# A change to a kernel

A Trainium2 kernel in raw Bass. Each change is traced through the code before it is run; then its result is given, and at the end why.

## The inputs

The reference program's inputs, by name, type and shape:

~~~text
x: float32 [3125, 256]
src: int32 [50000]
dst: int32 [50000]
edge_type_200: int32 [50000]
edge_type_8: int32 [50000]
L0_gnn_W1: float32 [256, 256]
L0_gnn_b1: float32 [256]
L0_gnn_W2: float32 [256, 256]
L0_gnn_b2: float32 [256]
L0_gnn_W3: float32 [256, 256]
L0_gnn_b3: float32 [256]
L1_gnn_weight: float32 [8, 256, 256]
L1_gnn_gamma: float32 [256]
L1_gnn_beta: float32 [256]
L2_gnn_W0_self: float32 [256, 256]
L2_gnn_W0_neigh: float32 [256, 256]
L2_gnn_b0: float32 [256]
L2_gnn_W1_self: float32 [256, 256]
L2_gnn_W1_neigh: float32 [256, 256]
L2_gnn_b1: float32 [256]
L2_gnn_W2_self: float32 [256, 256]
L2_gnn_W2_neigh: float32 [256, 256]
L2_gnn_b2: float32 [256]
L3_gnn_rel_emb: float32 [200, 256]
L3_gnn_weight_neighbor: float32 [256, 256]
L3_gnn_a: float32 [768, 1]
L3_gnn_W3: float32 [768, 768]
L3_gnn_loop_weight: float32 [256, 256]
L3_gnn_evolve_loop_weight: float32 [256, 256]
~~~

## The kernel

This version passes the check below. Parts that the changes do not touch are left out, as marked.

~~~python
import concourse.bass as bass
from concourse import mybir
from contextlib import ExitStack
F32 = mybir.dt.float32
BF16 = mybir.dt.bfloat16
F16 = mybir.dt.float16
I16 = mybir.dt.int16
I32 = mybir.dt.int32
ALU = mybir.AluOpType
ACT = mybir.ActivationFunctionType
AX = mybir.AxisListType
P = 128
N = 3125
D = 256
E = 50000
NT = -(-N // P)
# ... lines 17 to 29 left out
UN = 5
# ... lines 31 to 33 left out
        self.sem = ctx.enter_context(nc.semaphore(name))
# ... lines 35 to 38 left out
    def inc(self, ins, times=1):
# ... lines 40 to 48 left out
def edge_memory(nc, ctx, c, part):
# ... lines 50 to 62 left out
    c.xs = sb("xs", [P, UN, D])
# ... lines 64 to 66 left out
    c.bias = sb("bias", [P, 3, D])
# ... lines 68 to 79 left out
def allocate(nc, ctx, c):
    def sb(name, shape, dt=F32):
        return ctx.enter_context(nc.sbuf_tensor(name, shape, dt))
    def sem(name):
        return Count(ctx, nc, name)
# ... lines 85 to 92 left out
    c.ident = sb("ident", [P, P])
    c.ones = sb("ones", [P, P])
# ... lines 95 to 98 left out
    c.psum = [ctx.enter_context(nc.psum_tensor(f"bank{k}", [P, 512], F32)) for k in range(8)]
# ... lines 100 to 103 left out
    c.s_store = sem("stored")
# ... lines 105 to 109 left out
    c.s_scaled = sem("tile_scaled")
    c.s_tr = sem("tile_transposed")
    c.s_xt = sem("tile_xt_ready")
    c.s_lin = sem("tile_product_done")
    c.s_out = sem("tile_out_ready")
    c.s_odd = sem("odd_banks_out")
    c.s_slot = [sem(f"slot_stored{k}") for k in range(UN)]
    c.s_cols = sem("columns_staged")
    c.s_by = sem("scores_read_off")
    c.s_alpha = sem("alpha_ready")
    c.s_score = sem("scores_ready")
    c.s_rel = sem("relation_steps")
# ... lines 122 to 127 stand in the diff
    c.s_post = sem("tile_sum_ready")
    c.s_row = [sem(f"tile_loaded{k}") for k in range(2)]
    c.s_sent = [sem(f"tile_sent{k}") for k in range(2)]
    c.s_split = sem("groups_split")
    c.s_keep = sem("counts_kept")
    c.s_back = [sem(f"counts_loaded{k}") for k in range(NT // UN)]
    c.s_round = sem("counts_rounded")
# ... lines 135 to 138 left out
    c.planes = nc.dram_tensor("visit_planes", [6, P, NIP], F32, kind="Internal").ap()
    c.counts = nc.dram_tensor("count_matrix", [NT // UN, P, NT, UN * P], F16, kind="Internal").ap()
    c.rests = nc.dram_tensor("count_rests", [NT, P, NT * P], F16, kind="Internal").ap()
    c.xbuf = nc.dram_tensor("layer_input", [NT * P, D], F32, kind="Internal").ap()
    c.hbuf = [nc.dram_tensor(f"hidden{k}", [NT * P, D], F32, kind="Internal").ap() for k in range(2)]
    c.rec = nc.dram_tensor("edge_records", [EP, 4], I32, kind="Internal").ap()
    c.rtab = nc.dram_tensor("relation_table", [NT * P * NREL, D], F32, kind="Internal").ap()
    c.ltab = nc.dram_tensor("scored_table", [NT * P, D + 4], F32, kind="Internal").ap()
    c.tab = nc.dram_tensor("row_table", [NT * P, D], F32, kind="Internal").ap()
def phase_constants_and_planes(nc, c, p):
# ... lines 149 to 151 left out
    with nc.Block() as block:
        @block.gpsimd
        def _(pool):
# ... lines 155 to 163 left out
            ch.inc(nc.gpsimd.memset(c.ones[:, :], 1.0))
# ... lines 165 to 178 left out
        def _(dve):
# ... lines 180 to 182 left out
            ch.inc(v.tensor_scalar(c.ident[:, :], c.lane[:, :], p.part_no[:, 0:1], None, ALU.is_equal))
# ... lines 184 to 191 left out
            ch.step(v.tensor_tensor_scan(p.run[:, :, :].rearrange("p t j -> p (t j)"),
                                         p.zero[:, 0:1].broadcast_to([P, (NT + 1) * NC]), flat, 0.0,
                                         ALU.add, ALU.add))
# ... lines 195 to 198 left out
        def _(pe):
            pe.wait_ge(c.s_dve.sem, c.s_dve.n)
            nc.tensor.matmul(c.psum[0][:, 0:NT + 1], p.lower[:, :], p.cnt[:, :], start=True, stop=True)
            nc.tensor.matmul(c.psum[1][:, 0:NT + 1], c.ones[:, :], p.cnt[:, :], start=True, stop=True
                             ).then_inc(c.s_pe.sem, 1)
# ... lines 204 to 206 left out
    with nc.Block() as block:
        pe1 = c.s_pe.n
        @block.vector
        def _(dve):
# ... lines 211 to 214 left out
            ch.step(v.tensor_tensor_scan(p.base[:, 1:nb + 1], p.zero[:, 0:1].broadcast_to([P, nb]),
                                         c.psum[1][:, 0:nb], 0.0, ALU.add, ALU.add))
            ch.step(v.tensor_tensor(p.corr[:, :], p.base[:, 0:nb], c.psum[0][:, 0:nb], ALU.add))
            ch.step(v.tensor_tensor(p.corr[:, :], p.corr[:, :], p.before[:, 0:nb], ALU.subtract))
            ch.step(v.tensor_scalar(p.corr[:, :], p.corr[:, :], -1.0, None, ALU.add))
            ch.step(v.tensor_tensor(p.run[:, :, :], p.run[:, :, :],
                                    p.corr[:, :].unsqueeze(2).broadcast_to([P, nb, NC]), ALU.add))
            ch.step(v.tensor_tensor(p.run[:, :, :], p.run[:, :, :], p.inb[:, :, :], ALU.mult))
            ch.step(v.tensor_reduce(p.place[:, :], p.run[:, :, :].rearrange("p t j -> p j t"), AX.X, ALU.add))
# ... lines 224 to 227 left out
            ch.step(v.tensor_reduce(p.moved[:, 0:1], p.off[:, :], AX.X, ALU.add))
        @block.tensor
        def _(pe):
            pe.wait_ge(c.s_dve.sem, c.s_dve.n)
            nc.tensor.matmul(c.psum[2][:, 0:1], c.ones[:, :], p.moved[:, 0:1], start=True, stop=True
                             ).then_inc(c.s_pe.sem, 1)
    c.s_pe.n += 1
    with nc.Block() as block:
        dve1, pool1 = c.s_dve.n, c.s_pool.n
        @block.vector
        def _(dve):
            ch = Chain(dve, c.s_dve)
            ch.step(nc.vector.tensor_scalar(p.flag[:, 0:1], c.psum[2][:, 0:1], 1.0, None, ALU.min))
        @block.gpsimd
        def _(pool):
# ... lines 243 to 250 left out
            with pool.Else():
                with pool.Fori(0, NC) as j:
# ... lines 253 to 256 left out
                    nc.gpsimd.tensor_tensor(p.spare[:, 0:1], p.place_i[:, 0:1], p.place_i[:, 0:1], ALU.add)
# ... lines 258 to 260 left out
def phase_visits(nc, c, p):
# ... lines 262 to 266 left out
    with nc.Block() as block:
        @block.scalar
        def _(act):
            act.dma_start(tiles_view(c.xbuf), c.x[:, :, :]).then_inc(c.s_input.sem, 16)
        @block.gpsimd
        def _(pool):
            ch = Chain(pool, c.s_pool)
            ch.inc(nc.gpsimd.memset(p.last_dst[:, :], 0))
            ch.inc(nc.gpsimd.iota(p.visit_no[:, :], [[1, NIP]], base=0, channel_multiplier=0,
                                  allow_small_or_imprecise_dtypes=True))
            ch.inc(nc.gpsimd.iota(p.chunk_no[:, :], [[P, NQ]], base=0, channel_multiplier=1,
                                  allow_small_or_imprecise_dtypes=True))
        @block.sync
        def _(sp):
            sp.wait_ge(c.s_pool.sem, pool0 + 1)
            ends = c.rec.rearrange("(j e) k -> j (e k)", e=P)
            with nc.allow_non_contiguous_dma(reason="one word per chunk"):
                for q in range(NQ):
                    rows = P if q < NQ - 1 else tail
                    sp.dma_start(p.last_dst[0:rows, q:q + 1], ends[q * P:q * P + rows, 4 * (P - 1) + 1:4 * (P - 1) + 2]
                                 ).then_inc(c.s_load.sem, 16)
        @block.vector
        def _(dve):
# ... lines 290 to 301 left out
            with dve.Fori(1, NC // NLO // 2) as it:
                for s in range(2):
                    dve.wait_ge(c.s_pe.sem, pe0 + it * 2 + s)
                    onehots(it * 2 + 1 + s, (1 + s) % 2).then_inc(c.s_sel.sem, 1)
        @block.tensor
        def _(pe):
# ... lines 308 to 316 left out
            with pe.Fori(0, NC // NLO // 2) as it:
                for s in range(2):
                    pe.wait_ge(c.s_sel.sem, it * 2 + 2 + s)
# ... lines 320 to 344 left out
        def _(pe):
            pe.wait_ge(c.s_dve.sem, c.s_dve.n)
            for q in range(NQ):
                nc.tensor.matmul(c.psum[0][:, :], c.ones[:, :], p.gone[:, q, :],
                                 start=q == 0, stop=q == NQ - 1)
            ins = nc.tensor.matmul(c.psum[6][:, 0:1], c.ones[:, :], p.many[:, 0:1], start=True, stop=True)
            ins.then_inc(c.s_pe.sem, 1)
# ... lines 352 to 354 left out
        def _(dve):
            ch = Chain(dve, c.s_dve)
            v = nc.vector
            ch.inc(v.tensor_scalar(c.heavy[0:1, 0:1], c.psum[6][0:1, 0:1], 1.0, None, ALU.min))
            ch.step(v.tensor_scalar(p.chunk_row[:, :], c.psum[0][:, :], float(NC - 1), None, ALU.min))
            ch.step(v.tensor_tensor(p.tile_f[:, :], p.visit_no[:, :], p.chunk_row[:, :], ALU.subtract))
        @block.tensor
        def _(pe):
            pe.wait_ge(c.s_dve.sem, c.s_dve.n)
            for q in range(NQ):
                ins = nc.tensor.transpose(c.psum[1][:, q * P:(q + 1) * P], p.chunk_row[:, q * P:(q + 1) * P],
                                          c.ident[:, :])
            ins.then_inc(c.s_pe.sem, 1)
# ... lines 368 to 371 left out
        def _(dve):
            ch = Chain(dve, c.s_dve)
            ch.step(nc.vector.tensor_copy(p.chunk_of[:, :], c.psum[1][:, 0:NQ * P:P]))
            dve.wait_ge(c.s_fetch.sem, 16 * NQ)
            for k in range(4):
                ch.inc(nc.vector.tensor_copy(p.fetched_f[:, :, k, :],
                                             p.fetched[:, :, :].rearrange("p q (e k) -> p q e k", k=4)[:, :, :, k]))
        @block.gpsimd
        def _(pool):
            pool.wait_ge(c.s_dve.sem, dve1 + 1)
            rows = c.rec.rearrange("(j e) k -> j (e k)", e=P)
            for q in range(NQ):
                nc.gpsimd.indirect_dma_start(p.fetched[:, q, :], None, rows,
                                             bass.IndirectOffsetOnAxis(p.chunk_of[:, q:q + 1], 0)
                                             ).then_inc(c.s_fetch.sem, 16)
        @block.tensor
        def _(pe):
            pe.wait_ge(c.s_dve.sem, c.s_dve.n)
            for k in range(4):
                for q in range(NQ):
                    ins = nc.tensor.transpose(c.psum[2 + k][:, q * P:(q + 1) * P], p.fetched_f[:, q, k, :],
                                              c.ident[:, :])
            ins.then_inc(c.s_pe.sem, 1)
    c.s_pe.n += 1
    with nc.Block() as block:
# ... lines 397 to 427 left out
        def _(sp):
            sp.wait_ge(c.s_dve.sem, c.s_dve.n)
            for k, plane in enumerate((c.col_dst, p.src_plain, c.col_et)):
                sp.dma_start(c.planes[k, :, :], plane[:, :]).then_inc(c.s_store.sem, 16)
            for k, plane in enumerate((c.col_src, c.col_src8)):
                sp.dma_start(c.planes[3 + k, :, :].bitcast(I32), plane[:, :]).then_inc(c.s_store.sem, 16)
            sp.wait_ge(c.s_store.sem, c.s_store.n + 16 * 5)
            sp.wait_ge(c.s_input.sem, 16)
    c.s_store.n += 16 * 5
def phase_rsqrt(nc, c, out, inp, n):
    dve0, act0 = c.s_dve.n, c.s_scaled.n
    root, sq = c.root[:, 0:n], c.root[:, n:2 * n]
    with nc.Block() as block:
        @block.scalar
        def _(act):
            nc.scalar.activation(root, inp[:, :], ACT.Sqrt).then_inc(c.s_scaled.sem, 1)
        @block.vector
        def _(dve):
            ch = Chain(dve, c.s_dve)
            v = nc.vector
            dve.wait_ge(c.s_scaled.sem, act0 + 1)
# ... lines 449 to 474 left out
        p.before = sb("p_before", [P, NT + 2])
# ... lines 476 to 521 left out
def gather_groups(nc, c, pool, table, index, width):
    st0, mm0 = c.s_stage.n, c.s_mm.n
    def group(g, slot, first):
# ... lines 525 to 528 left out
        pool.wait_ge(c.s_stage.sem, g + (st0 + 1))
        nc.gpsimd.tensor_tensor(c.idle[:, 0:1], c.node_no[:, 0:1], c.node_no[:, 0:1], ALU.add)
# ... lines 531 to 536 left out
    with pool.Fori(1, NG // DEEP) as it:
        for slot in range(DEEP):
            group(it * DEEP + slot, slot, False)
def phase_edges(nc, c, m, table, index):
# ... lines 541 to 543 left out
    with nc.Block() as block:
        @block.gpsimd
        def _(pool):
            gather_groups(nc, c, pool, table, index, D)
        @block.vector
        def _(dve):
            def group(g, half, first):
                if not first:
# ... lines 552 to 556 left out
                if not (first and half == 0):
# ... lines 558 to 566 left out
            with dve.Fori(1, NG // 2) as it:
                for half in range(2):
                    group(it * 2 + half, half, False)
        @block.tensor
        def _(pe):
# ... lines 572 to 574 left out
            def group(g, slot, turn, first):
# ... lines 576 to 578 left out
                for j in range(GRP):
                    k = slot * GRP + j
                    pe.wait_ge(c.s_gat[k].sem, turn * 16 + (gat0[k] + 16))
                    if first and j == 0:
# ... lines 583 to 593 left out
            with pe.Fori(1, NG // DEEP) as it:
                for slot in range(DEEP):
                    group(it * DEEP + slot, slot, it, False)
        @block.scalar
        def _(act):
            for t in range(NT):
                end = act.value_load(c.ends[0:1, t:t + 1], min_val=1, max_val=NI)
                act.wait_ge(c.s_mm.sem, end + mm0)
                nc.scalar.copy(c.acc[:, t, 0:D], c.psum[0][:, 0:D]).then_inc(c.s_taken.sem, 1)
# ... lines 603 to 612 left out
        def _(sp):
            for dst, src in loads:
                sp.dma_start(dst, src).then_inc(c.s_load.sem, 16)
            sp.wait_ge(c.s_load.sem, c.s_load.n + 16 * len(loads))
# ... lines 617 to 619 left out
def each_tile(eng, body):
    with eng.Fori(0, NT // UN) as it:
        for s in range(UN):
            body(it * UN + s, s)
def tile_of(ap, t):
    return ap[:, bass.ds(t, 1), :].rearrange("p o d -> p (o d)")
def col_of(ap, t):
    return ap[:, bass.ds(t, 1)]
def phase_norm(nc, c, from_dram=None, loads=(), to_dram=None, magnitudes=False):
    groups = [slice(g * UN, (g + 1) * UN) for g in range(NT // UN)]
    row0 = [x.n for x in c.s_back]
    with nc.Block() as block:
# ... lines 632 to 642 left out
        def _(dve):
            v = nc.vector
            ch = Chain(dve, c.s_dve)
            for g, tiles in enumerate(groups):
                if from_dram is not None:
                    dve.wait_ge(c.s_back[g].sem, row0[g] + 32)
                ch.step(v.tensor_tensor(c.x[:, tiles, :], c.x[:, tiles, :], c.h[:, tiles, :], ALU.add))
# ... lines 650 to 655 left out
            ch.step(v.tensor_scalar(c.var[:, :], c.mv[:, :, 1], EPS, None, ALU.add))
# ... lines 657 to 664 left out
    with nc.Block() as block:
# ... lines 666 to 678 left out
        def _(sp):
            if to_dram is not None:
                whole = to_dram.shape[0] // P
                for g in range(len(groups)):
                    sp.wait_ge(c.s_dve.sem, dve0 + step * (g + 1))
                    tiles = slice(g * UN, min((g + 1) * UN, whole))
                    sp.dma_start(to_dram[tiles.start * P:tiles.stop * P, :].rearrange("(t p) d -> p t d", p=P),
                                 c.x[:, tiles, :]).then_inc(c.s_store.sem, 16)
                if whole < NT:
                    sp.dma_start(to_dram[whole * P:N, :], c.x[0:LAST, whole, :]).then_inc(c.s_store.sem, 16)
                sp.wait_ge(c.s_store.sem, c.s_store.n + 16 * parts)
    if to_dram is not None:
        c.s_store.n += 16 * parts
def phase_start(nc, c):
    with nc.Block() as block:
        @block.vector
        def _(dve):
            ch = Chain(dve, c.s_dve)
            ch.step(nc.vector.memset(c.x[:, NT - 1, :], 0.0))
            nc.vector.memset(c.valid[:, :], 0.0).then_inc(c.s_add.sem, 1)
        @block.gpsimd
        def _(pool):
            ch = Chain(pool, c.s_pool)
            ch.inc(nc.gpsimd.iota(c.node_no[:, :], [[0, P]], base=0, channel_multiplier=1,
                                  allow_small_or_imprecise_dtypes=True))
            ch.step(nc.gpsimd.iota(c.lane_r[:, :], [[1, R]], base=0, channel_multiplier=0,
                                   allow_small_or_imprecise_dtypes=True))
# ... lines 706 to 723 stand in the diff
                nc.scalar.copy(c.xt[:, s, :], banks_t[s]).then_inc(c.s_xt.sem, 1)
                if not early:
                    act.wait_ge(c.s_slot[s].sem, turn_of(t) * 16 + slot0[s])
                for q in range(0, QB, 2):
                    act.wait_ge(c.s_lin.sem, t * QB + (lin0 + q + 1))
                    nc.scalar.copy(rows[:, s, q * 512:(q + 1) * 512], c.psum[3 + q][:, :]).then_inc(c.s_out.sem, 1)
            unrolled(act, body)
        @block.vector
        def _(dve):
            def body(t, s, early):
                if not early:
                    dve.wait_ge(c.s_slot[s].sem, turn_of(t) * 16 + slot0[s])
                for q in range(1, QB, 2):
                    dve.wait_ge(c.s_lin.sem, t * QB + (lin0 + q + 1))
                    nc.vector.tensor_copy(rows[:, s, q * 512:(q + 1) * 512], c.psum[3 + q][:, :]
                                          ).then_inc(c.s_odd.sem, 1)
# ... lines 740 to 763 stand in the diff
                sp.wait_ge(c.s_out.sem, t * (QB // 2) + (out0 + QB // 2))
                sp.wait_ge(c.s_odd.sem, t * (QB // 2) + (c.s_odd.n + QB // 2))
                sp.dma_start(dram[t * P:(t + 1) * P, :], rows[:, s, :]).then_inc(c.s_slot[s].sem, 16)
            for t in range(NT):
                body(t, t % UN, False)
            for s in range(UN):
                sp.wait_ge(c.s_slot[s].sem, slot0[s] + 16 * (NT // UN))
    for s in (c.s_scaled, c.s_tr, c.s_xt):
        s.n += NT
    c.s_lin.n += NT * QB
    c.s_out.n += NT * QB // 2
# ... lines 775 to 781 left out
def unrolled(eng, body):
    Turn.now = 0
    for s in range(UN):
        body(s, s, True)
    with eng.Fori(1, NT // UN) as it:
        Turn.now = it
        for s in range(UN):
            body(it * UN + s, s, False)
def phase_batch_norm(nc, c):
    groups = [slice(g * UN, (g + 1) * UN) for g in range(NT // UN)]
    def add_up(data, tiles, tail):
        for t in range(tiles.start, tiles.stop):
            ins = nc.tensor.matmul(c.psum[0][:, 0:D], tail if t == NT - 1 else c.ones[:, :], data[:, t, :],
                                   start=t == 0, stop=t == NT - 1)
        return ins
    with nc.Block() as block:
        @block.tensor
        def _(pe):
            add_up(c.accd, slice(0, NT), c.ones[:, :]).then_inc(c.s_pe.sem, 1)
        @block.vector
        def _(dve):
            ch = Chain(dve, c.s_dve)
            ch.inc(nc.vector.tensor_scalar(c.valid[:, :], c.node_no[:, :], float(LAST), None, ALU.is_lt))
    c.s_pe.n += 1
    dve0 = c.s_dve.n
    with nc.Block() as block:
        @block.gpsimd
        def _(pool):
            for tiles in groups:
                ins = nc.gpsimd.tensor_tensor(c.x[:, tiles, :], c.x[:, tiles, :],
                                              c.bias[:, 1:2, :].broadcast_to([P, UN, D]), ALU.add)
                Chain(pool, c.s_pool).inc(ins)
        @block.vector
        def _(dve):
            v = nc.vector
            ch = Chain(dve, c.s_dve)
            ch.step(v.tensor_scalar(c.mean[:, :], c.psum[0][:, 0:D], 1.0 / N, None, ALU.mult))
            for tiles in groups:
                ch.step(v.tensor_tensor(c.accd[:, tiles, :], c.accd[:, tiles, :],
                                        c.mean[:, :].unsqueeze(1).broadcast_to([P, UN, D]), ALU.subtract))
                ch.inc(v.tensor_tensor(c.h[:, tiles, :], c.accd[:, tiles, :], c.accd[:, tiles, :], ALU.mult))
        @block.tensor
        def _(pe):
            for g, tiles in enumerate(groups):
                pe.wait_ge(c.s_dve.sem, dve0 + 2 * g + 3)
                ins = add_up(c.h, tiles, c.valid[:, :])
            ins.then_inc(c.s_pe.sem, 1)
    c.s_pe.n += 1
    with nc.Block() as block:
        @block.vector
        def _(dve):
            ch = Chain(dve, c.s_dve)
            ch.step(nc.vector.tensor_scalar(c.mean[:, :], c.psum[0][:, 0:D], 1.0 / N, EPS, ALU.mult, ALU.add))
    phase_rsqrt(nc, c, c.gain, c.mean, D)
    with nc.Block() as block:
        @block.vector
        def _(dve):
            v = nc.vector
            ch = Chain(dve, c.s_dve)
            ch.step(v.tensor_tensor(c.gain[:, :], c.gain[:, :], c.bias[:, 0, :], ALU.mult))
            for tiles in groups:
                ch.inc(v.tensor_tensor(c.h[:, tiles, :], c.accd[:, tiles, :],
                                       c.gain[:, :].unsqueeze(1).broadcast_to([P, UN, D]), ALU.mult))
def transpose_relations(nc, c, m):
    rest = R - P
    for k in range(2):
        nc.tensor.transpose(c.psum[0][:, k * D:k * D + P], m.rel[:, 0, k * P:(k + 1) * P], c.ident[:, :])
        ins = nc.tensor.transpose(c.psum[0][:, k * D + P:k * D + R], m.rel[0:rest, 1, k * P:(k + 1) * P],
                                  c.ident[0:rest, 0:rest])
# ... lines 851 to 853 left out
def phase_relation_scores(nc, c, m):
    pe0, act0 = c.s_pe.n, c.s_scaled.n
# ... lines 856 to 860 left out
    with nc.Block() as block:
        @block.vector
        def _(dve):
            v = nc.vector
            ch = Chain(dve, c.s_dve)
            for q in range(6):
                ch.step(v.tensor_tensor_reduce(out=c.h[:, 4:7, :].rearrange("p t d -> p (t d)"), in0=w3[:, q, :],
                                               in1=a_row, scale=1.0, scalar=0.0, op0=ALU.mult, op1=ALU.add,
# ... lines 869 to 872 left out
        def _(pe):
            transpose_relations(nc, c, m).then_inc(c.s_pe.sem, 1)
        @block.scalar
        def _(act):
            act.wait_ge(c.s_pe.sem, pe0 + 1)
            for k in range(2):
                ins = nc.scalar.copy(m.rel_t[:, k, :], c.psum[0][:, k * D:k * D + R])
            ins.then_inc(c.s_scaled.sem, 1)
    c.s_pe.n += 1
    c.s_scaled.n += 1
    with nc.Block() as block:
        @block.tensor
        def _(pe):
            for k in range(2):
                ins = nc.tensor.matmul(c.psum[1][:, 0:R], m.wide[:, k, :], m.rel_t[:, k, :], start=k == 0, stop=k == 1)
            ins.then_inc(c.s_pe.sem, 1)
        @block.vector
        def _(dve):
            ch = Chain(dve, c.s_dve)
            dve.wait_ge(c.s_pe.sem, c.s_pe.n + 1)
            ch.inc(nc.vector.tensor_copy(m.rel_score[:, :], c.psum[1][:, 0:R]))
            ch.inc(nc.vector.memset(m.by_rel[:, NI:NIP], 0.0))
    c.s_pe.n += 1
def phase_attention_weights(nc, c, m):
    pe0, act0 = c.s_pe.n, c.s_scaled.n
# ... lines 898 to 901 left out
    with nc.Block() as block:
# ... lines 903 to 915 left out
        def _(pe):
            transpose_relations(nc, c, m).then_inc(c.s_pe.sem, 1)
            pe.wait_ge(c.s_scaled.sem, act0 + 1)
# ... lines 919 to 925 left out
        def _(act):
            act.wait_ge(c.s_pe.sem, pe0 + 1)
            for k in range(2):
                ins = nc.scalar.copy(m.rel_t[:, k, :], c.psum[0][:, k * D:k * D + R])
            ins.then_inc(c.s_scaled.sem, 1)
    c.s_pe.n += 2
    c.s_scaled.n += 1
def phase_node_scores(nc, c, m):
    tr0, xt0, lin0, out0 = (s.n for s in (c.s_tr, c.s_xt, c.s_lin, c.s_out))
    banks = [c.psum[t][:, 0:D] for t in range(4)]
    with nc.Block() as block:
        @block.scalar
        def _(act):
            for t in range(NT):
                act.wait_ge(c.s_tr.sem, tr0 + t + 1)
                if t >= 4:
                    act.wait_ge(c.s_lin.sem, lin0 + t - 3)
                nc.scalar.copy(c.xt[:, t % 4, :], banks[t % 4]).then_inc(c.s_xt.sem, 1)
        @block.tensor
        def _(pe):
            def transposes(t):
                if t >= 4:
                    pe.wait_ge(c.s_xt.sem, xt0 + t - 3)
                for k in range(2):
                    ins = nc.tensor.transpose(banks[t % 4][:, k * P:(k + 1) * P], c.x[:, t, k * P:(k + 1) * P],
                                              c.ident[:, :])
                ins.then_inc(c.s_tr.sem, 1)
            def products(t):
                bank = c.psum[4 + t % 4]
                pe.wait_ge(c.s_xt.sem, xt0 + t + 1)
                if t >= 4:
                    pe.wait_ge(c.s_out.sem, out0 + t - 3)
# ... lines 958 to 963 left out
                ins.then_inc(c.s_lin.sem, 1)
# ... lines 965 to 971 left out
        def _(dve):
            for t in range(NT):
                bank = c.psum[4 + t % 4]
                dve.wait_ge(c.s_lin.sem, lin0 + t + 1)
                nc.vector.tensor_copy(m.dst_score[:, t * P:(t + 1) * P], bank[:, 0:P])
                nc.vector.tensor_copy(c.acc[:, t, D:D + 1], bank[:, P:P + 1]).then_inc(c.s_out.sem, 1)
        @block.sync
        def _(sp):
            for g in range(NT // UN):
                tiles = slice(g * UN, (g + 1) * UN)
                sp.wait_ge(c.s_out.sem, out0 + (g + 1) * UN)
                sp.dma_start(c.ltab.rearrange("(t p) d -> p t d", p=P)[:, tiles, :], c.acc[:, tiles, 0:D + 4]
                             ).then_inc(c.s_store.sem, 16)
            sp.wait_ge(c.s_store.sem, c.s_store.n + 16 * (NT // UN))
# ... lines 986 to 988 left out
def phase_attention_edges(nc, c, m):
# ... lines 990 to 993 left out
    with nc.Block() as block:
        @block.gpsimd
        def _(pool):
            gather_groups(nc, c, pool, c.ltab, c.col_src, D + 4)
        @block.scalar
        def _(act):
            def relations(g, half, first):
                if not first:
                    act.wait_ge(c.s_mm.sem, g * GRP + (mm0 - GRP))
                for j in range(GRP):
                    nc.scalar.activation(m.rel_hot[:, half * GRP + j, :], m.lane_r[:, :], ACT.Square,
                                         bias=c.col_et[:, bass.ds(g * GRP + j, 1)]).then_inc(c.s_rel.sem, 1)
                act.wait_ge(c.s_rel.sem, g * GRP + (rel0 + GRP))
                hot = m.rel_hot[:, half * GRP:(half + 1) * GRP, :]
                nc.scalar.activation(hot, hot, ACT.Relu, bias=c.ones[:, 0:1], scale=-1.0).then_inc(c.s_hot.sem, 1)
# ... lines 1009 to 1011 left out
            def take(g, first):
                word = act.value_load(c.words[0:1, bass.ds(g, 1)], min_val=0, max_val=NT << GRP)
                with act.If((word & ((1 << GRP) - 1)) != 0):
                    tile = word >> GRP
                    for j in range(1 if first else 0, GRP):
                        begins = (word >> j) & 1
                        with act.If(begins == 1):
                            act.wait_ge(c.s_mm.sem, g * GRP + (mm0 + j))
                            into = c.acc[:, bass.ds(within_tiles(tile), 1), :].rearrange("p o d -> p (o d)")
                            nc.scalar.copy(into, c.psum[0][:, 0:D + R]).then_inc(c.s_taken.sem, 1)
# ... lines 1022 to 1034 left out
            nc.scalar.copy(c.acc[:, NT - 1, :], c.psum[0][:, 0:D + R]).then_inc(c.s_taken.sem, 1)
# ... lines 1036 to 1083 left out
        def _(pe):
            def products(j, slot, start):
                sel, k = c.sel[:, (slot % 2) * GRP + j, :], slot * GRP + j
                nc.tensor.matmul(c.psum[0][:, 0:D], sel, c.gat[:, k, 0:D], start=start, stop=False,
                                 skip_group_check=True)
                nc.tensor.matmul(c.psum[0][:, D:D + R], sel, m.rel_hot[:, (slot % 2) * GRP + j, :], start=False,
                                 stop=False, skip_group_check=True).then_inc(c.s_mm.sem, 1)
# ... lines 1091 to 1126 left out
def phase_attention_linear(nc, c, m):
    sc0, tr0, xt0, lin0, out0, dve0 = (s.n for s in (c.s_scaled, c.s_tr, c.s_xt, c.s_lin, c.s_out, c.s_dve))
    rest = R - P
    banks = [(c.psum[0], c.psum[1], c.psum[2], c.psum[3]), (c.psum[4], c.psum[5], c.psum[6], c.psum[7])]
    with nc.Block() as block:
        @block.vector
        def _(dve):
# ... lines 1134 to 1136 left out
            first = c.s_dve.n
            for t in range(NT):
                b = banks[t % 2]
                if t >= 2:
                    dve.wait_ge(c.s_tr.sem, tr0 + t - 1)
                dve.wait_ge(c.s_lin.sem, lin0 + t + 1)
                v.tensor_scalar(c.tmp[:, t % 2, :], b[2][:, 0:D], 0.0, None, ALU.max).then_inc(c.s_dve.sem, 1)
                dve.wait_ge(c.s_dve.sem, first + 2 * t + 1)
                v.scalar_tensor_tensor(c.h[:, t, :], b[3][:, 0:D], c.has_in[:, t:t + 1], c.tmp[:, t % 2, :],
                                       ALU.mult, ALU.add).then_inc(c.s_dve.sem, 1)
                dve.wait_ge(c.s_dve.sem, first + 2 * t + 2)
                v.scalar_tensor_tensor(c.h[:, t, :], b[3][:, D:2 * D], m.no_in[:, t:t + 1], c.h[:, t, :],
                                       ALU.mult, ALU.add).then_inc(c.s_out.sem, 1)
            c.s_dve.n += 2 * NT
        @block.scalar
        def _(act):
            for t in range(NT):
                b = banks[t % 2]
                if t >= 2:
                    act.wait_ge(c.s_lin.sem, lin0 + t - 1)
                act.wait_ge(c.s_tr.sem, tr0 + t + 1)
                nc.scalar.copy(m.xt3[:, t % 2, 0:2 * D], b[0][:, :])
                nc.scalar.copy(m.xt3[:, t % 2, 2 * D:3 * D], b[1][:, 0:D]).then_inc(c.s_xt.sem, 1)
        @block.tensor
        def _(pe):
            def transposes(t):
                b = banks[t % 2]
                if t >= 2:
                    pe.wait_ge(c.s_xt.sem, xt0 + t - 1)
# ... lines 1166 to 1171 left out
                ins.then_inc(c.s_tr.sem, 1)
            def products(t):
                b = banks[t % 2]
                pe.wait_ge(c.s_xt.sem, xt0 + t + 1)
                if t >= 2:
                    pe.wait_ge(c.s_out.sem, out0 + t - 1)
# ... lines 1178 to 1185 left out
                ins.then_inc(c.s_lin.sem, 1)
# ... lines 1187 to 1203 left out
def phase_build_counts(nc, c):
# ... lines 1205 to 1216 left out
    with nc.Block() as block:
        @block.sync
        def _(sp):
            for dst, k in ((col_dst, 0), (col_src, 1)):
                sp.dma_start(dst, c.planes[k, :, :]).then_inc(c.s_load.sem, 16)
            for k, (dst, src) in enumerate(counts_parts(c)):
                sp.wait_ge(c.s_taken.sem, tak0 + NB * UN * (k + 1))
                sp.dma_start(dst, src).then_inc(c.s_keep.sem, 16)
        @block.gpsimd
        def _(pool):
            nc.gpsimd.iota(lane16, [[1, NT * P]], base=0, channel_multiplier=0,
                           allow_small_or_imprecise_dtypes=True).then_inc(c.s_pool.sem, 1)
        @block.vector
        def _(dve):
            dve.wait_ge(c.s_load.sem, load0 + 32)
            dve.wait_ge(c.s_pool.sem, pool0 + 1)
            def group(g, half, first):
                if not (first and half < 2):
# ... lines 1235 to 1239 left out
                for j in range(GS):
                    if not (first and half == 0 and j < RING):
# ... lines 1242 to 1246 left out
            with dve.Fori(1, NG // 2) as it:
                for half in range(2):
                    group(it * 2 + half, half, False)
        @block.tensor
        def _(pe):
# ... lines 1252 to 1262 left out
            def products(j, half, start, ended):
# ... lines 1264 to 1271 left out
            def group(g, half, first):
# ... lines 1273 to 1275 left out
                for j in range(GS):
                    pe.wait_ge(c.s_hot.sem, g * GS + (hot0 + j + 1))
                    if first and j == 0:
                        products(j, half, True, None)
                        continue
                    begins = (word >> j) & 1
                    with pe.If(begins == 1):
                        with pe.If(heavy == 1):
                            leave_rest(within_tiles(tile))
                        products(j, half, True, tile)
                    with pe.Else():
                        products(j, half, False, None)
# ... lines 1288 to 1290 left out
            with pe.Fori(1, NG // 2) as it:
                for half in range(2):
                    group(it * 2 + half, half, False)
# ... lines 1294 to 1296 left out
        def _(act):
            heavy = act.value_load(c.heavy[0:1, 0:1], min_val=0, max_val=1)
            def bank(b, buf):
                n = min(per_bank, NT - b * per_bank)
                return nc.scalar.copy(buf[:, b * per_bank:b * per_bank + n, :],
# ... lines 1302 to 1325 left out
def phase_split(nc, c, source, loads, reload=False):
    RG = UN
    ring = c.raw[:, 1280:1280 + 2 * RG * D].rearrange("p (s t d) -> p s t d", s=2, t=RG)
    load0, dve0, pe0, act0, spl0 = (x.n for x in (c.s_load, c.s_dve, c.s_pe, c.s_scaled, c.s_split))
    row0 = [x.n for x in c.s_row]
    turns = NT // RG
    with nc.Block() as block:
# ... lines 1333 to 1344 left out
        def _(pe):
            pe.wait_ge(c.s_dve.sem, dve0 + 1)
            nc.tensor.transpose(c.psum[7][0:1, 0:P], c.biggest[:, 0:1], c.ident[:, :]).then_inc(c.s_pe.sem, 1)
            pe.wait_ge(c.s_dve.sem, dve0 + 2)
            nc.tensor.matmul(c.psum[6][:, 0:1], c.ones[0:1, :], c.biggest[0:1, 1:2], start=True, stop=True
                             ).then_inc(c.s_pe.sem, 1)
        @block.vector
        def _(dve):
# ... lines 1353 to 1361 left out
            ch.inc(v.tensor_scalar(c.scale_i[:, 1:2], c.scale_i[:, 0:1], -float(14 << 23), None, ALU.add))
            ch.step(v.tensor_scalar(c.scale_i[:, 2:3], c.scale_i[:, 0:1], -1.0, float(268 << 23), ALU.mult, ALU.add))
            for g in range(turns):
                dve.wait_ge(c.s_scaled.sem, act0 + g + 1)
# ... lines 1366 to 1369 left out
        def _(act):
            act.wait_ge(c.s_dve.sem, dve0 + 6)
            for g in range(turns):
                act.wait_ge(c.s_row[g % 2].sem, row0[g % 2] + 16 * (g // 2 + 1))
                nc.scalar.activation(c.hs[:, g * RG:(g + 1) * RG, 0:D], ring[:, g % 2, :, :], ACT.Copy,
                                     scale=c.scale_i[:, 2:3].bitcast(F32)).then_inc(c.s_scaled.sem, 1)
# ... lines 1376 to 1380 left out
    c.s_scaled.n += turns
# ... lines 1382 to 1384 left out
FIRST, CONV, CONV_LAST, SAGE, SAGE_LAST = range(5)
def phase_dense(nc, c, kind, layer, source, target):
    sage = kind in (SAGE, SAGE_LAST)
    sums = kind != FIRST
    linear = kind != CONV_LAST
    own = kind == FIRST or sage
# ... lines 1391 to 1394 left out
    bias = raw[:, 1024:1280]
    at = 1280
    row, tmp, y = ring(at, D), ring(at + 2 * D, D), ring(at + 4 * D, D)
    xt, out = ring(at + 6 * D, 2 * D), ring(at + 10 * D, D)
    scaled = tmp if kind == FIRST else row
    NK = 4 if sage else 2
    agg0, half0, post0, xs0, tr0, xt0, lin0, out0 = (x.n for x in (
        c.s_agg, c.s_half, c.s_post, c.s_scaled, c.s_tr, c.s_xt, c.s_lin, c.s_out))
# ... lines 1403 to 1408 stand in the diff
    ready, ready0 = (c.s_low, low0) if sage else (c.s_scaled, xs0)
    factor = {CONV: c.dinv, CONV_LAST: c.dinv, SAGE: c.ideg, SAGE_LAST: c.ideg, FIRST: c.dinv}[kind]
    with nc.Block() as block:
        @block.gpsimd
        def _(pool):
            if sums:
                heavy = pool.value_load(c.heavy[0:1, 0:1], min_val=0, max_val=1)
# ... lines 1416 to 1421 left out
        def _(dve):
# ... lines 1423 to 1427 left out
            def post(m):
                dve.wait_ge(c.s_half.sem, half0 + m + 1)
                if m >= 2:
                    if not linear:
                        dve.wait_ge(c.s_sent[m % 2].sem, sent0[m % 2] + 16 * (m // 2))
                    else:
                        dve.wait_ge(c.s_tr.sem if sage else c.s_scaled.sem, (tr0 if sage else xs0) + m - 1)
                v.scalar_tensor_tensor(y[:, m % 2, :], c.psum[m % 2][:, D:2 * D], c.factor[:, m:m + 1],
                                       tmp[:, m % 2, :], ALU.mult, ALU.add).then_inc(c.s_low.sem, 1)
                if not sage:
                    dve.wait_ge(c.s_low.sem, low0 + m + 1)
                    v.tensor_tensor(y[:, m % 2, :], y[:, m % 2, :], bias, ALU.add
                                    ).then_inc(c.s_post.sem, 1)
            for m in range(NT + 2):
                if sums and m < NT:
                    post(m)
                k = m - 2
                if linear and k >= 0:
                    dve.wait_ge(c.s_lin.sem, lin0 + k + 1)
# ... lines 1447 to 1455 stand in the diff
        @block.scalar
        def _(act):
            for m in range(NT + 1):
                if reload and 1 <= m + 1 < NT // UN:
                    src, dst = counts_parts(c)[m + 1]
                    act.dma_start(dst, src).then_inc(c.s_back[m + 1].sem, 16)
                if sums and m < NT:
# ... lines 1463 to 1465 left out
                    elif m >= 2:
# ... lines 1467 to 1469 left out
                if m < NT and linear and not sage:
                    if kind == FIRST:
# ... lines 1472 to 1474 left out
                    if m >= 2:
                        act.wait_ge(c.s_tr.sem, tr0 + m - 1)
                    nc.scalar.activation(scaled[:, m % 2, :], (row if kind == FIRST else y)[:, m % 2, :], ACT.Copy,
                                         scale=c.dinv[:, m:m + 1]).then_inc(c.s_scaled.sem, 1)
                k = m - 1
                if linear and k >= 0:
                    act.wait_ge(c.s_tr.sem, tr0 + k + 1)
                    if k >= 2:
                        act.wait_ge(c.s_lin.sem, lin0 + k - 1)
                    nc.scalar.copy(xt[:, k % 2, 0:NK * P], c.psum[2 + k % 2][:, 0:NK * P]).then_inc(c.s_xt.sem, 1)
        @block.tensor
        def _(pe):
            if sums:
                heavy = pe.value_load(c.heavy[0:1, 0:1], min_val=0, max_val=1)
            def aggregate(m, slot, first):
                if not first:
                    pe.wait_ge(c.s_low.sem, m + (low0 - 1))
                    pe.wait_ge(c.s_half.sem, m + (half0 - 1))
                def add(lhs, k, start=False):
                    return nc.tensor.matmul(c.psum[slot][:, :], lhs, c.hs[:, k, :], start=start, stop=False,
                                            skip_group_check=True)
                for k in range(NT - 1):
                    add(c.at[:, k, bass.ds(m * P, P)], k, k == 0)
                with pe.If(heavy == 1):
                    pe.wait_ge(c.s_rest.sem, m * 16 + (rest0 + 16))
                    for k in range(NT):
                        ins = add(c.rest[:, k * P:(k + 1) * P], k)
                    ins.then_inc(c.s_rest_used.sem, 1)
                ins = add(c.at[:, NT - 1, bass.ds(m * P, P)], NT - 1)
                if not sage:
# ... lines 1505 to 1508 left out
            def transposes(m, slot, first):
                if own and sage:
                    pe.wait_ge(c.s_row[slot].sem, row_turn(m) * 16 + row0[slot] + 16)
                pe.wait_ge(ready.sem, m + (ready0 + 1))
                if not first:
                    pe.wait_ge(c.s_xt.sem, m + (xt0 - 1))
                for k in range(NK):
                    src = (row if k < 2 else y) if sage else scaled
                    ins = nc.tensor.transpose(c.psum[2 + slot][:, k * P:(k + 1) * P],
                                              src[:, slot, (k % 2) * P:(k % 2 + 1) * P], c.ident[:, :])
                ins.then_inc(c.s_tr.sem, 1)
            def product(m, slot, first):
                pe.wait_ge(c.s_xt.sem, m + (xt0 + 1))
                if not first:
                    pe.wait_ge(c.s_out.sem, m + (out0 - 1))
# ... lines 1524 to 1533 stand in the diff
            def step(m, early):
                if sums and m < NT:
                    aggregate(m, m % 2, m < 2)
                if linear and 1 <= m <= NT:
                    transposes(m - 1, (m - 1) % 2, m - 1 < 2)
                if linear and m >= 2:
                    product(m - 2, m % 2, m - 2 < 2)
            def loop_step(base, it, s):
                m = it * 2 + (base + s)
# ... lines 1543 to 1545 left out
                if linear:
                    Turn.now = it + (base + s - 1) // 2
                    transposes(it * 2 + (base + s - 1), 1 - par, False)
                    product(it * 2 + (base + s - 2), par, False)
# ... lines 1550 to 1556 left out
            with pe.Fori(0, (NT - BASE) // 2) as it:
                for s in range(2):
                    loop_step(BASE, it, s)
# ... lines 1560 to 1562 left out
        def _(sp):
            def load(m):
                if m >= 2:
                    sp.wait_ge((c.s_tr if sage else c.s_scaled).sem, (tr0 if sage else xs0) + m - 1)
                sp.dma_start(row[:, m % 2, :], source[m * P:(m + 1) * P, :]).then_inc(c.s_row[m % 2].sem, 16)
            def send(m):
                if linear:
                    sp.wait_ge(c.s_out.sem, out0 + m + 1)
# ... lines 1571 to 1578 left out
                    load(m + 1)
                if linear and m >= 2:
                    send(m - 2)
                if not linear and m < NT:
                    send(m)
            for k in range(2):
                sp.wait_ge(c.s_sent[k].sem, sent0[k] + 16 * ((NT + 1 - k) // 2))
# ... lines 1586 to 1591 stand in the diff
            x.n += NT
        if not sage:
            c.s_post.n += NT
        c.s_dve.n += 1
    if linear:
        for x in (c.s_tr, c.s_xt, c.s_lin, c.s_out):
            x.n += NT
        if not sage:
            c.s_scaled.n += NT
# ... lines 1601 to 1608 left out
def phase_spill(nc, c, pairs):
    with nc.Block() as block:
        @block.sync
        def _(sp):
            for dst, src in pairs:
                sp.dma_start(dst, src).then_inc(c.s_store.sem, 16)
            sp.wait_ge(c.s_store.sem, c.s_store.n + 16 * len(pairs))
    c.s_store.n += 16 * len(pairs)
# ... lines 1617 to 1619 left out
    ins = c.ins
# ... lines 1621 to 1635 left out
            def _(sp):
                sp.wait_ge(c.s_keep.sem, 16 * len(counts_parts(c)))
# ... lines 1638 to 1641 left out
def layer_relations(nc, c):
    ins = c.ins
    with ExitStack() as ctx:
# ... lines 1645 to 1654 left out
        phase_norm(nc, c, (c.xbuf, c.hbuf[1]),
# ... lines 1656 to 1659 left out
                   [(c.bias[:, 0, :], row_of(ins["L1_gnn_gamma"])), (c.bias[:, 1, :], row_of(ins["L1_gnn_beta"]))])
# ... lines 1661 to 1666 left out
def layer_sage(nc, c):
    ins = c.ins
    with ExitStack() as ctx:
        dense_memory(nc, ctx, c, "sage")
        w, b = weights_view(c), bias_view(c)
        for k in range(3):
# ... lines 1673 to 1677 left out
            phase_dense(nc, c, SAGE if k < 2 else SAGE_LAST, k, source, target)
# ... lines 1679 to 1712 left out
def build(nc, ins, out, stage=3):
    c = Core()
    c.ins = ins
    with ExitStack() as ctx:
        allocate(nc, ctx, c)
        with ExitStack() as first:
            edge_memory(nc, first, c, "prep")
# ... lines 1720 to 1726 left out
def kernel(**inputs):
# ... lines 1728 to 1734 left out
    for name in inputs:
        a = _np.ascontiguousarray(inputs[name])
        arrays[f"in_{name}"] = a
        args[short.get(name, name)] = nc.dram_tensor(f"in_{name}", a.shape, _mybir.dt.from_np(a.dtype),
                                                     kind="ExternalInput").ap()
    out = nc.dram_tensor("out_0", (N, D), _mybir.dt.float32, kind="ExternalOutput").ap()
# ... lines 1741 to 1743 left out
~~~

## The check

Each version is built for the chip and then run in the instruction-level simulator with its race detector on. The run must end, and the outputs must be finite and agree with the reference within bounds. A version can fail by a data race, a semaphore race, a deadlock, NaN or inf, wrong values, a read of memory that it has not written, or a refusal by the build. The simulator fills memory that was never written with NaN and refuses most reads of bytes that still belong to an earlier tile. The race detector takes semaphore waits and drains, with what follows from them, as order. Queue order serves between TensorE's matmuls and transposes, except in the row-tile case below; on another engine it does not order a compute instruction's write after an earlier compute instruction's read, whatever the distance. It also counts as data races, when nothing orders them, two engines on one PSUM bank and 32-partition quadrant, reads included; two matmuls from different row tiles of one tiling mode into one bank and quadrant; and two Pool instructions in which different Q7 cores both read or both write the same 16 partitions, the cores being counted from each operand's start partition. A wait on an engine's compute instruction covers its earlier compute instructions. Most reads of SBUF or PSUM bytes last written under another tensor's name are refused, padding included.

## Change 1, to the kernel above

~~~diff
--- before.py
+++ after.py
@@ -122,6 +122,8 @@
     c.s_hot = sem("source_onehots_ready")
     c.s_visit = sem("visits_counted")
     c.s_taken = sem("banks_taken")
+    c.s_biased = sem("tile_biased")
+    c.s_clipped = sem("tile_clipped")
     c.s_agg = sem("tile_aggregated")
     c.s_half = sem("tile_high_part")
     c.s_low = sem("tile_low_part")
@@ -706,18 +708,22 @@
     c.s_add.n += 1
 def phase_relation_table(nc, c):
     QB = NREL * D // 512
-    sc0, tr0, xt0, lin0, out0, st0 = (s.n for s in (c.s_scaled, c.s_tr, c.s_xt, c.s_lin, c.s_out, c.s_store))
+    sc0, tr0, xt0, lin0, out0 = (s.n for s in (c.s_scaled, c.s_tr, c.s_xt, c.s_lin, c.s_out))
     slot0 = [s.n for s in c.s_slot]
     banks_t = [c.psum[s // 2][:, (s % 2) * D:(s % 2 + 1) * D] for s in range(UN)]
     rows = c.acc[:, :, :].rearrange("p t d -> p (t d)")[:, 0:UN * NREL * D].rearrange("p (s n) -> p s n", s=UN)
     dram = c.rtab.rearrange("(n r) d -> n (r d)", r=NREL)
     with nc.Block() as block:
+        @block.gpsimd
+        def _(pool):
+            def body(t, s, early):
+                if not early:
+                    pool.wait_ge(c.s_tr.sem, t + (tr0 + 1 - UN))
+                nc.gpsimd.tensor_copy(c.xs[:, s, :], tile_of(c.x, t)).then_inc(c.s_scaled.sem, 1)
+            unrolled(pool, body)
         @block.scalar
         def _(act):
             def body(t, s, early):
-                if not early:
-                    act.wait_ge(c.s_tr.sem, t + (tr0 + 1 - UN))
-                nc.scalar.copy(c.xs[:, s, :], tile_of(c.x, t)).then_inc(c.s_scaled.sem, 1)
                 act.wait_ge(c.s_tr.sem, t + (tr0 + 1))
                 if not early:
                     act.wait_ge(c.s_lin.sem, t * QB + (lin0 + QB * (1 - UN)))
@@ -740,24 +746,36 @@
             unrolled(dve, body)
         @block.tensor
         def _(pe):
-            def body(t, s, early):
+            def transposes(t, s, early):
                 pe.wait_ge(c.s_scaled.sem, t + (sc0 + 1))
                 if not early:
                     pe.wait_ge(c.s_xt.sem, t + (xt0 + 1 - UN))
                 for k in range(2):
-                    ins = nc.tensor.transpose(banks_t[s][:, k * P:(k + 1) * P], c.xs[:, s, k * P:(k + 1) * P],
-                                              c.ident[:, :])
+                    ins = nc.tensor.transpose(banks_t[s][:, k * P:(k + 1) * P],
+                                              c.xs[:, s, k * P:(k + 1) * P], c.ident[:, :])
                 ins.then_inc(c.s_tr.sem, 1)
+            def products(t, s, first):
                 pe.wait_ge(c.s_xt.sem, t + (xt0 + 1))
                 for q in range(QB):
-                    if not (early and s == 0):
+                    if not first:
                         done = (c.s_out, out0) if q % 2 == 0 else (c.s_odd, c.s_odd.n)
                         pe.wait_ge(done[0].sem, t * (QB // 2) + (done[1] + q // 2 + 1 - QB // 2))
                     for k in range(2):
                         ins = nc.tensor.matmul(c.psum[3 + q][:, :], c.xt[:, s, k * P:(k + 1) * P],
                                                c.w[:, k, q * 512:(q + 1) * 512], start=k == 0, stop=k == 1)
                     ins.then_inc(c.s_lin.sem, 1)
-            unrolled(pe, body)
+            transposes(0, 0, True)
+            for t in range(UN):
+                transposes(t + 1, (t + 1) % UN, t + 1 < UN)
+                products(t, t, t == 0)
+            with pe.Fori(1, NT // UN - 1) as it:
+                for s in range(UN):
+                    transposes(it * UN + (s + 1), (s + 1) % UN, False)
+                    products(it * UN + s, s, False)
+            for t in range(NT - UN, NT):
+                if t + 1 < NT:
+                    transposes(t + 1, (t + 1) % UN, False)
+                products(t, t % UN, False)
         @block.sync
         def _(sp):
             def body(t, s, early):
@@ -1403,6 +1421,7 @@
     row0, sent0 = [x.n for x in c.s_row], [x.n for x in c.s_sent]
     dve0 = c.s_dve.n
     low0 = c.s_low.n
+    bias0, clip0 = c.s_biased.n, c.s_clipped.n
     rest0, used0, back0 = c.s_rest.n, c.s_rest_used.n, [x.n for x in c.s_back]
     reload = kind == SAGE and layer == 0
     BASE = 7
@@ -1447,9 +1466,14 @@
                     if k >= 2:
                         dve.wait_ge(c.s_sent[k % 2].sem, sent0[k % 2] + 16 * (k // 2))
                     p = c.psum[4 + k % 2][:, 0:D]
+                    if sage:
+                        v.tensor_tensor(out[:, k % 2, :], p, bias, ALU.add).then_inc(c.s_biased.sem, 1)
+                        dve.wait_ge(c.s_biased.sem, bias0 + k + 1)
+                        p = out[:, k % 2, :]
                     if kind == SAGE:
-                        v.tensor_scalar(out[:, k % 2, :], p, 0.0, None, ALU.max)
-                    else:
+                        v.tensor_scalar(p, p, 0.0, None, ALU.max).then_inc(c.s_clipped.sem, 1)
+                        dve.wait_ge(c.s_clipped.sem, clip0 + k + 1)
+                    elif not sage:
                         v.tensor_copy(out[:, k % 2, :], p)
                     v.tensor_reduce(c.amax[:, k:k + 1], p, AX.X, ALU.max, apply_absolute_value=True
                                     ).then_inc(c.s_out.sem, 1)
@@ -1524,10 +1548,7 @@
                 for k in range(NK):
                     ins = nc.tensor.matmul(c.psum[4 + slot][:, 0:D], xt[:, slot, k * P:(k + 1) * P],
                                            w[:, k % 2, (k // 2) * D:(k // 2 + 1) * D],
-                                           start=k == 0, stop=not sage and k == NK - 1)
-                if sage:
-                    ins = nc.tensor.matmul(c.psum[4 + slot][:, 0:D], c.ones[0:1, :], bias[0:1, :],
-                                           start=False, stop=True)
+                                           start=k == 0, stop=k == NK - 1)
                 ins.then_inc(c.s_lin.sem, 1)
             def row_turn(m):
                 return Turn.now if not isinstance(m, int) else m // 2
@@ -1586,6 +1607,10 @@
     if reload:
         for x in c.s_back:
             x.n += 16
+    if sage:
+        c.s_biased.n += NT
+    if kind == SAGE:
+        c.s_clipped.n += NT
     if sums:
         c.s_rest.n += 16 * NT
         for x in (c.s_agg, c.s_half, c.s_low, c.s_rest_used):
~~~

### Trace

1. The hunks in order.
- Hunk 1: two new semaphores, `s_biased` and `s_clipped`.
- Hunk 2: `st0` is dropped. The copy `c.x` to `c.xs[:, s, :]` moves from ScalarE to Pool, with its `s_tr` wait and its `s_scaled` increment.
- Hunk 3: the PE body is split into `transposes` and `products`. The transposes of tile t+1 are now issued before the products of tile t. It touches `banks_t` (psum 0 to 2), psum 3+q, `s_scaled`, `s_xt`, `s_tr`, `s_lin`, `s_out` and `s_odd`.
- Hunk 4: the bases `bias0` and `clip0`.
- Hunk 5: for the sage kinds DVE adds `bias` into `out`, for SAGE also clips in place, and reduces from `out`.
- Hunk 6: the bias matmul is removed and `stop` moves to `k == NK - 1`.
- Hunk 7: the counts of the two new semaphores advance by NT.

2. Constants and bank layout. NT = ceil(3125/128) = 25, UN = 5, D = 256. `banks_t = [c.psum[s // 2][:, (s % 2) * D:(s % 2 + 1) * D] ...]` puts the slots as follows. Slot 0 is bank 0, columns 0 to 255. Slot 1 is bank 0, columns 256 to 511. Slots 2 and 3 are the two halves of bank 1. Slot 4 is the lower half of bank 2. Each access spans all 128 partitions, so slots 0/1 and 2/3 share a bank in all four quadrants.

3. Can the build refuse anything? The Pool `tensor_copy` reads `c.x` and writes `c.xs`, both SBUF and both starting at partition 0, so Pool touches no PSUM. The new DVE add has one PSUM input (`p`) and one SBUF input (`bias`), which is legal. No printed line uses `st0`; the lines left out of this phase cannot be checked for it. Two semaphores are a small growth.

4. The Pool copy. For t = 0 to 4 it writes slots 0 to 4 with no wait, and these are disjoint bytes. For t = 5, slot 0, it waits for `s_tr >= tr0 + 1`, so the transposes of tile 0 have finished reading `xs[:, 0, :]`. For t = 24 it waits for `tr0 + 20`, tile 19, slot 4. On PE, `pe.wait_ge(c.s_scaled.sem, t + (sc0 + 1))` orders the read after the write. Pool is now the only source of `s_scaled` increments in this block, 25 in all, matching `s.n += NT`. Each Q7 core reads and writes the same 16 partitions in every copy. The write-after-read on `xs` is closed by the `s_tr` wait.

5. PE index coverage. The prologue issues transposes 0, then 1 to 5, with products 0 to 4. The loop `Fori(1, 4)` runs it = 1, 2, 3 and gives transposes 6 to 20 and products 5 to 19. The epilogue gives transposes 21 to 24 and products 20 to 24. Every tile appears once, so `s_tr` gains 25 and `s_lin` gains 25·QB. The slot `(s + 1) % UN` equals (t+1) % 5. `early` is true for tiles 0 to 4 only, and `first` is true for tile 0 only, as with the old `early and s == 0`.

6. Does a cycle of waits form? Transposes of tile 5 need `s_scaled >= sc0 + 6`, which needs `s_tr >= tr0 + 1`, long met. They also need `s_xt >= xt0 + 1`, met since products 0 waited for it. ScalarE at tile t copies `xt`, then the even banks of tile t, which need products t. Products t need only `s_xt >= xt0 + t + 1` and the bank copies of tile t-1. Transposes t+1 wait for nothing later than tile t-4 on ScalarE. All waits point backwards, so no deadlock arises.

7. Is a transpose into one half of a bank ordered against ScalarE reading the other half? In the old order the transposes of tile 1 came after the products of tile 0, and so after `pe.wait_ge(c.s_xt.sem, t + (xt0 + 1))`. ScalarE had then finished reading bank 0. The new first trip runs this way:
- PE runs `transposes(0, 0, True)`, writes bank 0 columns 0 to 255 and raises `s_tr` to tr0+1.
- ScalarE passes `act.wait_ge(c.s_tr.sem, t + (tr0 + 1))` and runs `nc.scalar.copy(c.xt[:, s, :], banks_t[s])`, reading bank 0.
- PE goes straight to `transposes(1, 1, True)`. Its only wait is `s_scaled >= sc0 + 2`, which comes from Pool. Pool's early copies wait for nothing, and the `s_xt` wait is skipped because `early` is true. It writes bank 0 columns 256 to 511.
- The wait on `s_xt >= xt0 + 1` comes only afterwards, in `products(0, 0, True)`.

ScalarE's read of tile 0 does not wait for `s_tr >= tr0 + 2`, and PE's write of tile 1 does not wait for `s_xt`. No chain of waits joins the two in either direction. The Trainium skill, "PSUM — Partial Sum Buffer", states that two engines on one bank and quadrant collide even at disjoint columns, and that PSUM must be guarded by bank and quadrant rather than by address. The check counts such a pair as a data race. This is an unordered TensorE write and ScalarE read on bank 0.

8. Later trips. Tile 3 (bank 1, upper half) is transposed after products 1, which waited only for `xt0 + 2`, while ScalarE's read of tile 2 in bank 1 raises `xt0 + 3`. That pair is unordered too. In the loop, tile 6 (slot 1) waits for `s_xt >= 6 + xt0 + 1 - 5 = xt0 + 2`, and products 4 gave `xt0 + 5`. The read of tile 5 in bank 0 raises `xt0 + 6`, so it is uncovered. The last such pair is tiles 22 and 23 in bank 1. Tile 2 against tile 1, and tile 5 against tile 4, lie in different banks and are safe.

9. The dense DVE change. The write of `out[:, k % 2, :]` follows the kept `s_sent` wait for k >= 2. The add increments `s_biased` and DVE waits for `bias0 + k + 1` before the in-place max. For SAGE it then waits for `clip0 + k + 1` before the reduce. Each same-engine read after write has its semaphore. `s_out` on the reduce covers the earlier add, so PE's reuse of bank 4+slot and the send are ordered. The counts advance by NT per call, matching k = 0 to 24.

10. Values in the dense change. The old matmul read `bias[0:1, :]`, and the new add reads all 128 partitions. The non-sage path already adds `bias` over all partitions. The load for the sage layer is left out, so its width cannot be confirmed. The old SAGE_LAST copy and the new add both give product plus bias. The reduce now takes clipped values for SAGE, which bounds the data that is sent on.

11. Forecast. The bank 0 conflict of step 7 lacks an ordering wait on every schedule and occurs on the first two tiles of `phase_relation_table`. No cycle, count mismatch or illegal operand shows in the printed lines, and the sage bias width is only an open point. The race detector is expected to report a PSUM bank conflict between the transposes of tile 1 and ScalarE's copy of tile 0.

Verdict before the run: it fails with a data race (chance of passing: 4 in 100).

### Result

The version failed with a data race.

~~~text
PsumBankConflict: PSUM bank conflict (core 0): Activation READ(bank0) and the earlier PE WRITE(bank0) both use PSUM bank 0, partitions 0-31, and nothing orders them: the earlier instruction is PE instruction #13085 and engine Activation is only synchronized with PE instructions through #13083.
Prior Instruction I-17366 :  PE Matmult out=[dt.float32@bank0_set+384:[[512, 128], [1, 128]]] in=[dt.float32@ident_set:[[128, 128], [1, 128]], dt.float32@xs_rel_set+384:[[1280, 128], [1, 128]]] start_tensor_calc=True stop_tensor_calc=True is_transpose=True tile_size=(128, 128) tile_position=(0, 0)  update:S[tile_transposed]++1
Current Instruction I-17125 : ACT TensorCopy wait:S[tile_transposed]>=76 out=[dt.float32@xt_rel_set:[[1280, 128], [1, 256]]] in=[dt.float32@bank0_set:[[512, 128], [1, 256]]]  update:S[tile_xt_ready]++1
~~~

## Trying a fix

Step 7 found it: PE #13085, at bank0+384, is the second transpose of tile 1; ScalarE's copy waiting for `tile_transposed` 76 reads tile 0 and knows PE only through #13083. Consecutive tiles need different banks, which keeps the early transpose. Step 8's pairs need the same cure.

~~~diff
--- before.py
+++ after.py
@@ -711,5 +711,5 @@
     sc0, tr0, xt0, lin0, out0 = (s.n for s in (c.s_scaled, c.s_tr, c.s_xt, c.s_lin, c.s_out))
     slot0 = [s.n for s in c.s_slot]
-    banks_t = [c.psum[s // 2][:, (s % 2) * D:(s % 2 + 1) * D] for s in range(UN)]
+    banks_t = [c.psum[s % 2 if s < 4 else 2][:, (s // 2 % 2) * D:(s // 2 % 2 + 1) * D] for s in range(UN)]
     rows = c.acc[:, :, :].rearrange("p t d -> p (t d)")[:, 0:UN * NREL * D].rearrange("p (s n) -> p s n", s=UN)
     dram = c.rtab.rearrange("(n r) d -> n (r d)", r=NREL)
~~~

Slots 0 to 4 now lie in banks 0, 1, 0, 1, 2, so neighbours differ, the wrap from slot 4 to 0 included. Before the transposes of t+2, the products of t have waited for `xt0 + t + 1`, so a shared bank has been read. The halves stay disjoint, and no bank or semaphore is added. The race stopped the run before the sage layers, whose bias width in left-out loads remains the main risk. Chance of passing: 87 in 100.

The patched version passed the check.

The pass confirms the new bank order and, in the simulator, the rest of the change; nothing was run on a chip. The patch cures the fault and keeps the early transposes, with no wait added. The forecast's "The race stopped the run before the sage layers" rests on left-out lines: the printed lines do not show which layer runs first. The sage `bias` width was likewise left open there.

## Why change 1 failed

The rule comes from the Trainium skill, "PSUM — Partial Sum Buffer": two engines on one bank and quadrant collide even at disjoint columns. Before the change, the wait `pe.wait_ge(c.s_xt.sem, t + (xt0 + 1))` of tile t preceded the transposes of tile t+1, so slots could share a bank.

On a chip, overlap in time raises status 1004 and gives the reader mostly wrong data (not run).

The trace in hindsight. Step 7, on the layout of step 2, decided it and named the reported pair.

The later pairs of step 8 (tiles 2/3, 5/6, 22/23) recount correctly; no run shows them, and the patched version lacks them, since those neighbours now sit in different banks.

Step 3 (`st0`) and step 10 (width of the sage `bias` load) rested on left-out lines. The patched version differs from the failing one in `banks_t` alone, so the build accepts the dropped name, and the outputs agree with the reference within bounds in the simulator. Step 3's "No printed line uses `st0`" is too wide as written: `gather_groups` prints a local `st0` of its own, while no printed line of the changed `phase_relation_table` uses the name.

To carry over. When a change issues the next tile's TensorE writes ahead of the wait that followed another engine's PSUM read, map each slot to its bank and check that a tile written early and a tile that may still be read use different banks or different 32-partition quadrants, or are still joined by a wait. Disjoint columns of one bank and quadrant do not separate them.
